# A change to a kernel

A Trainium2 kernel in raw Bass. Each change is traced through the code before it is run; then its result is given, and at the end why.

## The inputs

From the reference program:

~~~python
kernel_name = 'mk_adaln_ffn_d1_seqx_r4_7a4c13'
~~~

The reference program's inputs, by name, type and shape:

~~~text
x: float32 [32, 256, 256]
fside_BxSxS_0: float32 [32, 256, 256]
itok_B_0_5: int32 [32]
L0_cond_braak_embed: float32 [6, 256]
L0_ffn_norm_w: float32 [256]
L0_ffn_w1: float32 [1024, 256]
L0_ffn_w3: float32 [1024, 256]
L0_ffn_w2: float32 [256, 1024]
L0_ffn_gate_w: float32 [8, 256]
L0_ffn_a1: float32 [8, 16, 256]
L0_ffn_b1: float32 [8, 1024, 16]
L0_ffn_a3: float32 [8, 16, 256]
L0_ffn_b3: float32 [8, 1024, 16]
L0_ffn_a2: float32 [8, 16, 1024]
L0_ffn_b2: float32 [8, 256, 16]
~~~

## The kernel

This version passes the check below. Parts that the changes do not touch are left out, as marked.

~~~python
from contextlib import ExitStack
import concourse.bass as bass
from concourse import mybir
from concourse.alu_op_type import AluOpType as ALU
F32 = mybir.dt.float32
F32R = mybir.dt.float32r
BF16 = mybir.dt.bfloat16
I32 = mybir.dt.int32
ACT = mybir.ActivationFunctionType
AXIS = mybir.AxisListType
P = 128
BATCH, S, D = 32, 256, 256
F, E, R = 1024, 8, 16
STAGES = 6
ER = E * R
SC = S // P
DC = D // P
FC = F // P
TILE = 512
KT = TILE // P
TILES = BATCH * S // TILE
COLS = BATCH * SC
SCALING = 32.0 / 16.0
EPS = 1e-06
RING = 4
# ... lines 26 to 31 stand in the diff
    with ctx:
        def sem(name):
            return ctx.enter_context(nc.semaphore(name))
        def sems(name, n):
            return [sem(f"{name}{k}") for k in range(n)]
        def sb(stack, name, shape, dt=F32):
            return stack.enter_context(nc.sbuf_tensor(name, shape, dt))
        bank = [ctx.enter_context(nc.psum_tensor(f"bank{k}", [P, 512], F32)) for k in range(8)]
        t_scratch = nc.dram_tensor("t_scratch", [BATCH * P, DC * S], F32, kind="Internal").ap()
        hot_scratch = nc.dram_tensor("hot_scratch", [2, E, COLS, P], BF16, kind="Internal").ap()
        scale_scratch = nc.dram_tensor("scale_scratch", [2, COLS, P], F32, kind="Internal").ap()
        sb(ctx, "pad_w", [P, 352])
        ident = sb(ctx, "ident", [P, P])
        def split(name, shape, stack=ctx, gaps=(0, 0)):
            parts = []
# ... lines 47 to 61 left out
        stage_id = sb(ctx, "stage_id", [STAGES, 1])
# ... lines 63 to 84 left out
        bias = sb(ctx, "bias", [P, SC, BATCH])
# ... lines 86 to 90 left out
        early = ExitStack()
        w1_in = sb(early, "w1_in", [P, FC, D])
        w3_in = sb(early, "w3_in", [P, FC, D])
        w2_in = sb(early, "w2_in", [P, DC, F])
        b1_in = sb(early, "b1_in", [P, E, FC * R])
        b3_in = sb(early, "b3_in", [P, E, FC * R])
        b1_by_j = sb(early, "b1_by_j", [P, FC, E, R])
        b3_by_j = sb(early, "b3_by_j", [P, FC, E, R])
        a1_in = sb(early, "a1_in", [ER, D])
        a3_in = sb(early, "a3_in", [ER, D])
        a2_in = sb(early, "a2_in", [ER, F])
        b2_in = sb(early, "b2_in", [P, DC, E, R])
        x_in = [sb(early, f"x_in{k}", [P, SC, D]) for k in range(RING)]
        kv = [sb(early, f"kv{k}", [P, SC, D]) for k in range(RING)]
        q = [sb(early, f"q{k}", [P, SC, D]) for k in range(2)]
        qT = [split(f"qT{k}", [P, DC * S], early) for k in range(2)]
        kT = [split(f"kT{k}", [P, DC * S], early, ((8, 16), (24, 32))[k]) for k in range(2)]
        sb(early, "pad_kT", [P, 48])
        prob = [sb(early, f"prob{k}", [P, SC, S]) for k in range(2)]
        value = [split(f"value{k}", [P, SC, D], early) for k in range(2)]
        probT = [split(f"probT{k}", [P, SC * S], early, ((16, 16), (32, 48))[k]) for k in range(2)]
# ... lines 112 to 117 stand in the diff
        stage_hot = sb(early, "stage_hot", [STAGES, BATCH])
        early.close()
        late = ctx
        t_in = [sb(late, f"t_in{k}", [P, 2, DC, S]) for k in range(2)]
        t_hi = [sb(late, f"t_hi{k}", [P, DC, TILE], F32R) for k in range(2)]
        t_lo = [sb(late, f"t_lo{k}", [P, DC, TILE], F32R) for k in range(2)]
        mask1 = [sb(late, f"mask1_{k}", [ER, TILE], BF16) for k in range(2)]
        mask_d = [sb(late, f"mask_d{k}", [ER, TILE], BF16) for k in range(2)]
        rho = [sb(late, f"rho{k}", [P, TILE]) for k in range(2)]
        rstd = [sb(late, f"rstd{k}", [P, TILE]) for k in range(2)]
        v_full = [sb(late, f"v_full{k}", [ER, TILE]) for k in range(4)]
        v_hi = [sb(late, f"v_hi{k}", [ER, TILE], F32R) for k in range(4)]
        v_lo = [sb(late, f"v_lo{k}", [ER, TILE], F32R) for k in range(4)]
        silu_a = [sb(late, f"silu_a{k}", [P, TILE]) for k in range(2)]
# ... lines 132 to 149 left out
        embed_loaded = sem("embed_loaded")
        gate_loaded = sem("gate_loaded")
        a13_loaded = sem("a13_loaded")
        w1_loaded = sem("w1_loaded")
        w1_rest_loaded = sem("w1_rest_loaded")
        w3_loaded = sem("w3_loaded")
        w2_loaded = sem("w2_loaded")
        a2_loaded = sem("a2_loaded")
        b2_loaded = sem("b2_loaded")
        b_loaded = sem("b_loaded")
        stage_ready = sem("stage_ready")
        gate_wT_ready = sem("gate_wT_ready")
        gate_w_copied = sem("gate_w_copied")
        b_ordered = sem("b_ordered")
        wT_ready = sem("wT_ready")
        w_hi_ready = sem("w_hi_ready")
# ... lines 166 to 175 stand in the diff
        qT_hi_ready = sem("qT_hi_ready")
        kT_hi_ready = sem("kT_hi_ready")
        qkT_lo_ready = sem("qkT_lo_ready")
        scores_ready = sem("scores_ready")
        max_ready = sem("max_ready")
        prob_ready = sem("prob_ready")
        value_hi_ready = sem("value_hi_ready")
        value_lo_ready = sem("value_lo_ready")
        probT_ready = sem("probT_ready")
        probT_hi_ready = sem("probT_hi_ready")
        probT_lo_ready = sem("probT_lo_ready")
        o_ready = sem("o_ready")
        oT_copied = sem("oT_copied")
        gate_placed = sem("gate_placed")
# ... lines 190 to 239 left out
        def f32(ap):
            return ap.bitcast(F32)
# ... lines 242 to 279 left out
        B_STEPS = range(3, 5)
        A13_JOB, W1_JOB, W3_JOB = 0, 1, 5
        B_LOADS, GATE_LOADS, A13_LOADS, B2_LOADS = 2, 2, 2, 2
        ROUTE_STEP = JOB_STEPS[-1] + 1
        TILE_LOADS = 16 * 5
        def jobs_of(c):
            first = HEAD_JOBS + JOBS_PER_STEP * c
            return range(first, min(first + JOBS_PER_STEP, JOBS))
        qT_bank, kT_bank, score_bank, probT_bank, o_bank, gate_bank, row_bank, bias_bank = bank
        w_bank = bank[6:8]
        EXTRA_JOB = 3
        def job_bank(n):
            return gate_bank if n == EXTRA_JOB else w_bank[n % 2]
        GATE_STRIDE = P + E
        DVE_BIAS = 4
# ... lines 295 to 300 stand in the diff
        def v_order(c):
            return (0, 2, 1, 3) if c == 0 else (0, 1, 2, 3)
        def v_count(c, k):
            return 4 * c + v_order(c).index(k) + 1
        def chunk_no(c, j=0):
            return FC * c + j
        def s_at(c, j):
            k = chunk_no(c, j) % S_RING
            return s_hi[k], s_lo[k]
        def by_half(ap):
            return ap.rearrange("p b d s -> p d b s")
        def of_tile(ap):
            return ap.rearrange("p d (b s) -> p d b s", b=2)
        h1_bank, h3_bank = (bank[0], bank[2]), (bank[1], bank[3])
        y_bank, sa_bank, ba_bank = (bank[4], bank[5]), bank[6], bank[7]
# ... lines 316 to 327 stand in the diff
                if c >= RING:
                    sp.wait_ge(value_lo_ready, c - RING + 1)
                sp.dma_start(kv[c % RING][:, :, :], side_rows[bass.ds(SC * c, SC)].rearrange("k p d -> p k d")
                             ).then_inc(kv_loaded[c % RING], 16)
            def store(c):
                sp.wait_ge(oT_copied, c + 1)
                sp.dma_start(t_scratch[bass.ds(P * c, P), :].rearrange("p (n s) -> p n s", s=P).rearrange(
                             "p (d h) s -> p d h s", d=DC), oT[c % 2][:, :, :, 0:P]
                             ).then_inc(t_stored[c % 2], 16)
            def store_rows(r):
                sp.wait_ge(rows_copied, r + 1)
                cols = bass.ds(GCOLS * r, GCOLS)
                sp.dma_start(hot_scratch[:, :, cols].rearrange("w e c n -> (w e) c n"), hot_rows[:, :]
                             ).then_inc(rows_stored, 16)
                sp.dma_start(scale_scratch[:, cols], scale_rows[:, :]).then_inc(rows_stored, 16)
            def step(c):
                if 5 <= c + 3 < BATCH:
                    load_kv(c + 3)
                if c + 4 < BATCH:
# ... lines 347 to 350 left out
            sp.dma_start(a1_in[:, :], a1.rearrange("e r d -> (e r) d")).then_inc(a13_loaded, 16)
            sp.dma_start(a3_in[:, :], a3.rearrange("e r d -> (e r) d")).then_inc(a13_loaded, 16)
# ... lines 353 to 355 left out
            sp.dma_start(w1_in[:, 0:FC // 2], w1_rows[:, 0:FC // 2]).then_inc(w1_loaded, 16)
            load_xs(2)
            sp.dma_start(w1_in[:, FC // 2:FC], w1_rows[:, FC // 2:FC]).then_inc(w1_rest_loaded, 16)
            load_kv(2)
            sp.dma_start(w3_in[:, :, :], w3.rearrange("(p j) d -> p j d", j=FC)).then_inc(w3_loaded, 16)
# ... lines 361 to 363 left out
            sp.dma_start(w2_in[:, :, :], w2.rearrange("(c p) f -> p c f", p=P)).then_inc(w2_loaded, 16)
            sp.dma_start(b1_in[:, :, :], b1.rearrange("e (p j) r -> p e (j r)", j=FC)).then_inc(b_loaded, 16)
            load_kv(4)
            sp.dma_start(b3_in[:, :, :], b3.rearrange("e (p j) r -> p e (j r)", j=FC)).then_inc(b_loaded, 16)
            sp.dma_start(a2_in[:, :], a2.rearrange("e r f -> (e r) f")).then_inc(a2_loaded, 16)
            for c in range(DC):
                sp.dma_start(b2_in[:, c], b2[:, c * P:(c + 1) * P, :].rearrange("e p r -> p e r")
# ... lines 371 to 373 left out
            def load_t(c):
                par = c % 2
                sp.dma_start(t_in[par][:, :, :, :].rearrange("p b c s -> p b (c s)"),
                             t_seqs[bass.ds(2 * c, 2)].rearrange("b p n -> p b n")
                             ).then_inc(tile_loaded[par], 16)
            def load_masks(c):
                par, cols = c % 2, bass.ds(KT * c, KT)
                for w, dst in enumerate((mask1, mask_d)):
                    rows = hot_scratch[w, :, cols].rearrange("e k n -> e (k n)").unsqueeze(1)
                    sp.dma_start(dst[par][:, :], rows.to_broadcast([E, R, TILE])).then_inc(tile_loaded[par], 16)
            def load_scales(c):
                par, cols = c % 2, bass.ds(KT * c, KT)
                for w, dst in enumerate((rho, rstd)):
                    row = scale_scratch[w, cols].rearrange("k n -> (k n)")
                    sp.dma_start(dst[par][:, :], row.partition_broadcast(P)).then_inc(tile_loaded[par], 16)
            def load_tile(c):
                sp.wait_ge(z_lo_ready, c - 1)
                sp.wait_ge(t_lo_ready, c - 1)
                load_t(c)
                sp.wait_ge(rows_stored, 32 * (c // 2 + 1))
                load_masks(c)
                load_scales(c)
            def load_tile_part(k):
                c = k // 3
                if k == 0:
                    sp.wait_ge(wT_ready, JOBS)
                    for p in range(2):
                        sp.wait_ge(t_stored[p], 32)
                    load_t(c)
                    store_rows(0)
                if k == 1:
                    sp.wait_ge(rows_stored, 32)
# ... lines 406 to 414 left out
            def load_x(c):
                sp.dma_start(x_out[c % 2][:, :, :],
                             x_rows[bass.ds(KT * c, KT)].rearrange("k p d -> p k d")
                             ).then_inc(x_loaded[c % 2], 16)
            def store_out(c):
                half = KT // 2
                for ready, k in ((out_a_ready, 0), (out_b_ready, half)):
                    sp.wait_ge(ready, c + 1)
                    sp.dma_start(out_rows[bass.ds(KT * c + k, half)].rearrange("k p d -> p k d"),
                                 x_out[c % 2][:, k:k + half, :]).then_inc(out_stored[c % 2], 16)
            def last_store_out(c):
                for k in range(KT):
                    sp.wait_ge(out_block_ready, k + 1)
                    sp.dma_start(out_rows[KT * c + k], x_out[c % 2][:, k, :]).then_inc(out_stored[c % 2], 16)
            def stored(c):
                sp.wait_ge(out_stored[c % 2], 32 * (c // 2 + 1))
            for c in range(ROWS_STEP, BATCH):
# ... lines 432 to 434 left out
            store(BATCH - 1)
            for k in range(2):
                sp.wait_ge(t_stored[k], 16 * BATCH // 2)
            sp.wait_ge(gate_ready, BATCH)
# ... lines 439 to 447 left out
            store_rows(1)
            for c in range(1, TILES - 1):
                tile(c, routes=c in ROUTE_TILES)
            store_out(TILES - 2)
            last_store_out(TILES - 1)
            stored(TILES - 2)
            sp.wait_ge(out_stored[(TILES - 1) % 2], 32 * (TILES // 2 - 1) + 16 * KT)
        @block.gpsimd
        def _(pool):
            nc.gpsimd.memset(ident[:, :], 0.0).then_inc(const_ready, 1)
            pool.wait_ge(const_ready, 1)
            nc.gpsimd.affine_select(out=ident[:, :], in_=ident[:, :], compare_op=ALU.not_equal, fill=1.0,
                                    base=0, pattern=[[-1, P]], channel_multiplier=1).then_inc(const_ready, 1)
            nc.gpsimd.iota(rank_key[:, :], pattern=[[-1, E]], base=E, channel_multiplier=0,
# ... lines 462 to 476 stand in the diff
                last.then_inc(q_ready, 1)
            def place_gate(k):
                pool.wait_ge(gate_w_copied, 1)
                for dc in range(DC):
                    last = nc.gpsimd.tensor_copy(oT[k][:, dc, :, GATE],
                                                 gateT[:, dc, :].unsqueeze(1).to_broadcast([P, SC, E]))
                last.then_inc(gate_placed, 1)
            def step(c):
                if DVE_BIAS <= c + 2 < BATCH:
                    add_bias(c + 2)
                value_low(c)
                if c < 2:
                    place_gate(c)
            def t_low(c):
                pool.wait_ge(t_hi_ready, c + 1)
                for dc in range(DC):
                    last = nc.gpsimd.tensor_tensor(t_lo[c % 2][:, dc].rearrange("p (b s) -> p b s", b=2),
                                                   t_in[c % 2][:, :, dc],
# ... lines 495 to 500 stand in the diff
                    t_low(0)
                if c in B_STEPS:
                    src, dst = ((b1_in, b1_by_j), (b3_in, b3_by_j))[c - B_STEPS[0]]
                    pool.wait_ge(b_loaded, 16 * B_LOADS)
                    nc.gpsimd.tensor_copy(dst[:, :, :, :].rearrange("p j e r -> p e j r"),
                                          src[:, :, :].rearrange("p e (j r) -> p e j r", j=FC)
                                          ).then_inc(b_ordered, 1)
            def v_low(c, k):
                pool.wait_ge(v_hi_ready, v_count(c, k))
                nc.gpsimd.tensor_tensor(v_lo[k][:, :], v_full[k][:, :], f32(v_hi[k][:, :]),
                                        ALU.subtract).then_inc(v_lo_ready, 1)
            def add_residual(c):
                half = x_out[c % 2][:, KT // 2:KT, :]
                pool.wait_ge(y_scaled_ready, c + 1)
                pool.wait_ge(x_loaded[c % 2], 16 * (c // 2 + 1))
                nc.gpsimd.tensor_tensor(half, y_scaled[:, :, :], half, ALU.add).then_inc(out_b_ready, 1)
# ... lines 517 to 519 left out
            def tile(c):
                for k in v_order(c):
                    v_low(c, k)
                add_residual(c - 1)
                t_low(c + 1)
            for c in range(1, TILES - 1):
                tile(c)
            for k in v_order(TILES - 1):
                v_low(TILES - 1, k)
            add_residual(TILES - 2)
        @block.scalar
        def _(act):
            def weight_high(n):
                act.wait_ge(wT_ready, n + 1)
                for col, cols, hi, lo, scale in jobs[n][1]:
# ... lines 535 to 542 stand in the diff
                nc.scalar.activation(kT[0][0][:, :], kT_bank[:, :], ACT.Copy).then_inc(kT_hi_ready, 1)
                act.wait_ge(qkT_ready, 1)
                nc.scalar.activation(qT[0][0][:, :], qT_bank[:, :], ACT.Copy).then_inc(qT_hi_ready, 1)
            def value_high(c):
                act.wait_ge(kv_loaded[c % RING], 16 * (c // RING + 1))
                nc.scalar.activation(value[c % 2][0][:, :, :], kv[c % RING][:, :, :], ACT.Copy
                                     ).then_inc(value_hi_ready, 1)
            def exp(c):
                act.wait_ge(max_ready, c + 1)
                for h in range(SC):
                    last = nc.scalar.activation(prob[c % 2][:, h, :], score_bank[:, h * S:(h + 1) * S], ACT.Exp,
                                                bias=neg_max[c % 2][:, h:h + 1],
                                                accum_out=row_sum[:, SC * c + h:SC * c + h + 1])
                last.then_inc(prob_ready, 1)
            def probT_high(c):
                act.wait_ge(probT_ready, c + 1)
                nc.scalar.activation(probT[c % 2][0][:, :], probT_bank[:, :], ACT.Copy).then_inc(probT_hi_ready, 1)
            def copy_oT(c):
                act.wait_ge(o_ready, c + 1)
                if c >= 2:
                    act.wait_ge(t_stored[c % 2], 16 * (c // 2))
                nc.scalar.activation(oT[c % 2][:, :, :, 0:P].rearrange("p d h s -> p (d h) s"),
                                     o_bank[:, :].rearrange("p (n s) -> p n s", s=P), ACT.Copy).then_inc(oT_copied, 1)
            def exp_gap(r):
                act.wait_ge(gap_ready, r + 1)
                nc.scalar.activation(scales[:, 0, :], g_t[:, :], ACT.Exp).then_inc(rho_ready, 1)
            def copy_rows(r, src, first=False):
                act.wait_ge(rows_ready, r + 1)
                if not first:
                    act.wait_ge(rows_stored, 32 * r)
                nc.scalar.activation(hot_rows[:, :], src[:, 0:P], ACT.Copy)
                nc.scalar.activation(scale_rows[:, :], src[0:2 * GCOLS, P:2 * P], ACT.Copy).then_inc(rows_copied, 1)
            def copy_gate():
                act.wait_ge(gate_wT_ready, 1)
                for c in range(DC):
# ... lines 578 to 583 stand in the diff
                if c + 1 < BATCH:
                    qk_high(c + 1)
                if jobs_here and c > 0:
                    weight_high(jobs_of(c)[0])
                if c != 1:
                    exp(c)
                value_high(c)
                if c == 0:
                    copy_gate()
                if c >= 1:
                    copy_oT(c - 1)
# ... lines 595 to 600 stand in the diff
            act.dma_start(embed_in[:, :], embed).then_inc(embed_loaded, 16)
            act.dma_start(nw[:, :], norm_w.rearrange("(c p) -> p c", p=P),
                          allow_slow_non_contiguous=True).then_inc(gate_loaded, 16)
            act.dma_start(gate_in[:, :], gate_w).then_inc(gate_loaded, 16)
            first_qk_high()
            act.wait_ge(gate_loaded, 16 * GATE_LOADS)
            for n in range(HEAD_JOBS):
                weight_high(n)
            for c in range(ROWS_STEP):
                step(c, c in JOB_STEPS)
                if c == ROUTE_STEP + 7:
                    exp_gap(0)
            def t_high(c):
                act.wait_ge(t_scaled_ready, c + 1)
                nc.scalar.activation(of_tile(t_hi[c % 2][:, :, :]), by_half(t_in[c % 2][:, :, :, :]), ACT.Copy
                                     ).then_inc(t_hi_ready, 1)
            def v_high(c, k):
                act.wait_ge(v_ready, v_count(c, k))
                nc.scalar.activation(v_hi[k][:, :], v_full[k][:, :], ACT.Copy).then_inc(v_hi_ready, 1)
# ... lines 620 to 625 left out
            def down_high(c, j):
# ... lines 627 to 630 left out
                nc.scalar.activation(br_hi[j % 2][:, :], act_br[j % 2][:, :], ACT.Copy).then_inc(br_hi_ready, 1)
# ... lines 632 to 634 left out
                nc.scalar.activation(s_at(c, j)[0][:, :], act_s[j % 2][:, :], ACT.Copy).then_inc(s_hi_ready, 1)
            def z_high(c):
                act.wait_ge(z_ready, c + 1)
                nc.scalar.activation(z_hi[:, :], z_a[:, :], ACT.Copy).then_inc(z_hi_ready, 1)
            def last_z_high(c):
                for h in range(2):
                    act.wait_ge(z_ready, c + h + 1)
                    cols = slice(h * TILE // 2, (h + 1) * TILE // 2)
                    nc.scalar.activation(z_hi[:, cols], z_a[:, cols], ACT.Copy).then_inc(z_hi_ready, 1)
            def scale_y(c):
                act.wait_ge(y_ready, 2 * c + 2)
                act.wait_ge(rt_ready, c + 1)
                for k in range(KT // 2, KT):
                    last = nc.scalar.activation(y_scaled[:, k - KT // 2, :], y_bank[1][:, (k % 2) * D:(k % 2 + 1) * D],
                                                ACT.Copy, scale=rt[c % 2][:, k:k + 1])
                last.then_inc(y_scaled_ready, 1)
            def act_tile(c, first=False, last=False, routes=False):
                v_high(c, v_order(c)[0])
                v_high(c, v_order(c)[1])
                if first:
                    copy_oT(BATCH - 1)
# ... lines 656 to 680 left out
            def first_t_high(dc):
                act.wait_ge(t_scaled_ready, 1)
                last = nc.scalar.activation(t_hi[0][:, dc].rearrange("p (b s) -> p b s", b=2), t_in[0][:, :, dc],
                                            ACT.Copy)
# ... lines 685 to 687 left out
            for c in range(ROWS_STEP, BATCH):
# ... lines 689 to 697 left out
        def _(dve):
# ... lines 699 to 703 left out
            nc.vector.tensor_scalar(stage_hot[:, :], itok_f[:, :], stage_id[:, 0:1], None, ALU.is_equal
                                    ).then_inc(stage_ready, 1)
            dve.wait_ge(bias_ready, 1)
            nc.vector.tensor_copy(bias[:, :, :].rearrange("p h b -> p (h b)"), bias_bank[:, 0:SC * BATCH]
                                  ).then_inc(bias_copied, 1)
            dve.wait_ge(bias_copied, 1)
            def weight_low(n):
                dve.wait_ge(w_hi_ready, n + 1)
                for col, cols, hi, lo, scale in jobs[n][1]:
                    last = nc.vector.scalar_tensor_tensor(lo, job_bank(n)[:, col:col + cols], scale, f32(hi),
                                                          ALU.mult, ALU.subtract)
                last.then_inc(w_lo_ready, 1)
            def add_first_bias(c):
                if c >= 2:
                    dve.wait_ge(qkT_ready, c - 1)
                dve.wait_ge(xs_loaded[c], 16)
                for h in range(SC):
                    last = nc.vector.tensor_scalar(q[c % 2][:, h, :], x_in[c][:, h, :], bias[:, h, c:c + 1], None, ALU.add)
# ... lines 722 to 730 stand in the diff
            def first_qk_low():
                dve.wait_ge(kT_hi_ready, 1)
                nc.vector.tensor_tensor(kT[0][1][:, :], kT_bank[:, :], f32(kT[0][0][:, :]), ALU.subtract
                                        ).then_inc(kT_lo_ready, 1)
                dve.wait_ge(qT_hi_ready, 1)
                nc.vector.tensor_tensor(qT[0][1][:, :], qT_bank[:, :], f32(qT[0][0][:, :]), ALU.subtract
                                        ).then_inc(qkT_lo_ready, 1)
            def row_max(c):
                dve.wait_ge(scores_ready, c + 1)
                nc.vector.tensor_reduce(neg_max[c % 2][:, :], score_bank[:, :].rearrange("p (h t) -> p h t", h=SC),
                                        AXIS.X, ALU.max, negate=True).then_inc(max_ready, 1)
            def probT_low(c):
                dve.wait_ge(probT_hi_ready, c + 1)
                nc.vector.tensor_tensor(probT[c % 2][1][:, :], probT_bank[:, :], f32(probT[c % 2][0][:, :]),
                                        ALU.subtract).then_inc(probT_lo_ready, 1)
# ... lines 746 to 758 left out
            def bcast(ap):
                return ap.unsqueeze(2).to_broadcast([P, GCOLS, E])
            rank = rank_key[:, :].unsqueeze(1).to_broadcast([P, GCOLS, E])
# ... lines 762 to 768 left out
            def route_copy(r):
# ... lines 770 to 775 left out
                link(r, 2, nc.vector.tensor_tensor(g_z[:, :], mean_sq[:, cols], g_eps[:, :], ALU.add))
# ... lines 777 to 779 left out
            def route_rest(r):
                link(r, 8, nc.vector.scalar_tensor_tensor(g_logits[:, :, :], g_hot1[:, :, :], -3.0e38,
                                                          g_logits[:, :, :], ALU.mult, ALU.add))
# ... lines 783 to 785 left out
            def route_hots(r, first=False):
# ... lines 787 to 789 left out
                link(r, 15, nc.vector.tensor_tensor(hots[:, 1].rearrange("p e c -> p c e"), g_hot2[:, :, :], g_hot1[:, :, :], ALU.subtract))
# ... lines 791 to 797 left out
            def newton(r, n):
# ... lines 799 to 802 left out
                link(r, 20 + 3 * n, nc.vector.scalar_tensor_tensor(target, g_t[:, :], 1.5, g_y[:, :],
                                                                   ALU.add, ALU.mult))
            def rsqrt_seed(r):
                y_bits, z_bits = g_y[:, :].bitcast(I32), g_z[:, :].bitcast(I32)
                link(r, 16, nc.vector.tensor_scalar(y_bits, z_bits, 1, None, ALU.logical_shift_right))
                link(r, 17, nc.vector.tensor_scalar(y_bits, y_bits, -1.0, RSQRT_SEED, ALU.mult, ALU.add))
# ... lines 809 to 812 left out
            def route_gap(r):
                link(r, 27, nc.vector.tensor_tensor(g_t[:, :], g_top2[:, :], g_top1[:, :], ALU.subtract))
                nc.vector.tensor_tensor(g_t[:, :], g_t[:, :], scales[:, 1], ALU.mult).then_inc(gap_ready, 1)
            def route_weight(r):
                dve.wait_ge(rho_ready, r + 1)
                link(r, 28, nc.vector.tensor_scalar(g_y[:, :], scales[:, 0], 1.0, None, ALU.add))
# ... lines 819 to 857 left out
                    wait_tile(0, buffer_used=False)
                    scale_t(0, 0)
                if c == T0_STEPS[1]:
                    scale_t(0, 1)
                    load_weight(0, buffer_used=False)
            def step(c, jobs_here=False):
                if c != 1:
                    row_max(c)
                if c + 1 < BATCH:
                    qk_low(c + 1)
                if c == 1:
                    add_first_bias(c + 2)
                if jobs_here and c > 0:
                    weight_low(jobs_of(c)[0])
                if c >= 2:
# ... lines 873 to 878 stand in the diff
                if jobs_here and c == 0:
                    weight_low(jobs_of(c)[0])
                if jobs_here and len(jobs_of(c)) == 2:
                    weight_low(jobs_of(c)[1])
                beside(c)
            add_first_bias(0)
            first_qk_low()
            add_first_bias(1)
            for n in range(HEAD_JOBS):
                weight_low(n)
            def mask_u(c, first=False):
                dve.wait_ge(u_ready, c + 1)
                if first:
                    dve.wait_ge(value_lo_ready, BATCH)
# ... lines 893 to 903 left out
            def second_act(c, j):
# ... lines 905 to 914 left out
                nc.vector.tensor_tensor(act_s[j % 2][:, :], act_a[j % 2][:, :], act_br[j % 2][:, :], ALU.add
                                        ).then_inc(act_s_ready, 1)
            def down_low(c, j, last=False):
                n = chunk_no(c, j)
                dve.wait_ge(br_hi_ready, n + 1)
                low = nc.vector.tensor_tensor(br_lo[j % 2][:, :], act_br[j % 2][:, :], f32(br_hi[j % 2][:, :]),
                                              ALU.subtract)
# ... lines 922 to 924 left out
                hi, lo = s_at(c, j)
                nc.vector.tensor_tensor(lo[:, :], act_s[j % 2][:, :], f32(hi[:, :]), ALU.subtract
                                        ).then_inc(down_in_ready, 1)
            def last_mask_z(c):
# ... lines 929 to 932 left out
                for h, cols in enumerate(halves):
# ... lines 934 to 937 left out
                    nc.vector.tensor_tensor(z_a[:, cols], z_a[:, cols], z_b[:, cols], ALU.add).then_inc(z_ready, 1)
                for h, cols in enumerate(halves):
                    dve.wait_ge(z_hi_ready, c + h + 1)
                    nc.vector.tensor_tensor(z_lo[:, cols], z_a[:, cols], f32(z_hi[:, cols]), ALU.subtract
                                            ).then_inc(z_lo_ready, 1)
            def mask_z(c):
# ... lines 944 to 949 left out
                nc.vector.tensor_tensor(z_a[:, :], z_a[:, :], z_b[:, :], ALU.add).then_inc(z_ready, 1)
                dve.wait_ge(z_hi_ready, n)
                nc.vector.tensor_tensor(z_lo[:, :], z_a[:, :], f32(z_hi[:, :]), ALU.subtract).then_inc(z_lo_ready, 1)
            def add_residual(c, half, ready):
                dve.wait_ge(y_ready, 2 * c + half + 1)
                dve.wait_ge(x_loaded[c % 2], 16 * (c // 2 + 1))
                for h in range(KT // 2):
                    k = half * KT // 2 + h
                    last = nc.vector.scalar_tensor_tensor(x_out[c % 2][:, k, :], y_bank[half][:, h * D:(h + 1) * D],
                                                          rt[c % 2][:, k:k + 1], x_out[c % 2][:, k, :],
                                                          ALU.mult, ALU.add)
                last.then_inc(ready, 1)
            def last_add_residual(c):
                dve.wait_ge(x_loaded[c % 2], 16 * (c // 2 + 1))
                for k in range(KT):
                    dve.wait_ge(y_ready, 2 * c + k // 2 + 1)
                    nc.vector.scalar_tensor_tensor(x_out[c % 2][:, k, :], y_bank[k // 2][:, k % 2 * D:(k % 2 + 1) * D],
                                                   rt[c % 2][:, k:k + 1], x_out[c % 2][:, k, :],
                                                   ALU.mult, ALU.add).then_inc(out_block_ready, 1)
            def dve_tile(c, first=False, last=False, routes=False):
                mask_u(c, first)
                if first:
                    keep_gate(BATCH - 2)
# ... lines 973 to 976 left out
                for j in range(1, FC):
# ... lines 978 to 981 left out
                    if j == 1 and first:
                        keep_gate(BATCH - 1)
# ... lines 984 to 1000 left out
                    if j == 4 and first:
                        for k in range(2):
                            dve.wait_ge(t_stored[k], 16 * BATCH // 2)
            for c in range(BATCH):
# ... lines 1005 to 1013 left out
        def _(pe):
# ... lines 1015 to 1028 left out
            pe.wait_ge(embed_loaded, 16)
            pe.wait_ge(stage_ready, 2)
            for h in range(SC):
                last = nc.tensor.matmul(bias_bank[:, h * BATCH:(h + 1) * BATCH], embed_in[:, h * P:(h + 1) * P],
                                        stage_hot[:, :], start=True, stop=True)
            last.then_inc(bias_ready, 1)
            keep_clock(3)
            def weight_job(n):
# ... lines 1037 to 1047 left out
                if n == W2_JOB:
                    pe.wait_ge(w2_loaded, 16)
                if n == A2_JOB:
                    pe.wait_ge(a2_loaded, 16)
                if n == B2_JOB:
                    pe.wait_ge(b2_loaded, 16 * B2_LOADS)
                if n >= 2 and n != EXTRA_JOB:
                    pe.wait_ge(w_lo_ready, n - 1)
                for col, cols, src, rows in jobs[n][0]:
                    last = nc.tensor.transpose(job_bank(n)[0:P, col:col + cols], src, ident[0:rows, 0:rows])
                last.then_inc(wT_ready, 1)
            def transpose_seq(src, dst):
                for dc in range(DC):
                    for h in range(SC):
                        last = nc.tensor.transpose(dst[:, dc * S + h * P:dc * S + (h + 1) * P],
# ... lines 1063 to 1070 stand in the diff
                pe.wait_ge(kv_loaded[0], 16)
                transpose_seq(kv[0], kT_bank).then_inc(kT_ready, 1)
                for h, ready in enumerate((q_half_ready, q_ready)):
                    pe.wait_ge(ready, 1)
                    for dc in range(DC):
                        last = nc.tensor.transpose(qT_bank[:, dc * S + h * P:dc * S + (h + 1) * P],
                                                   q[0][:, h, dc * P:(dc + 1) * P], ident[:, :])
                last.then_inc(qkT_ready, 1)
            def scores(c):
                pe.wait_ge(qkT_lo_ready, c + 1)
                for h in range(SC):
                    for dc in range(DC):
                        last = product(score_bank[:, h * S:(h + 1) * S],
                                       at(qT[c % 2], ALL, slice(dc * S + h * P, dc * S + (h + 1) * P)),
                                       at(kT[c % 2], ALL, slice(dc * S, (dc + 1) * S)), dc == 0, dc == DC - 1)
                last.then_inc(scores_ready, 1)
            def first_scores():
                pe.wait_ge(kT_lo_ready, 1)
                pe.wait_ge(qT_hi_ready, 1)
                dst = [score_bank[:, h * S:(h + 1) * S] for h in range(SC)]
                qs = [[at(qT[0], ALL, slice(dc * S + h * P, dc * S + (h + 1) * P)) for dc in range(DC)] for h in range(SC)]
                ks = [at(kT[0], ALL, slice(dc * S, (dc + 1) * S)) for dc in range(DC)]
# ... lines 1093 to 1103 left out
            def transpose_prob(c):
                pe.wait_ge(prob_ready, c + 1)
                for tc in range(SC):
                    for h in range(SC):
                        last = nc.tensor.transpose(probT_bank[:, tc * S + h * P:tc * S + (h + 1) * P],
                                                   prob[c % 2][:, h, tc * P:(tc + 1) * P], ident[:, :])
                last.then_inc(probT_ready, 1)
            def attend(c):
                pe.wait_ge(value_lo_ready, c + 1)
                pe.wait_ge(probT_lo_ready, c + 1)
                for dc in range(DC):
                    for tc in range(SC):
                        last = product(o_bank[:, dc * S:(dc + 1) * S],
                                       at(value[c % 2], ALL, tc, slice(dc * P, (dc + 1) * P)),
                                       at(probT[c % 2], ALL, slice(tc * S, (tc + 1) * S)), tc == 0, tc == SC - 1)
# ... lines 1119 to 1125 left out
                for h in range(SC):
                    for dc in range(DC):
                        last = nc.tensor.matmul(gate_bank[:, h * GATE_STRIDE:(h + 1) * GATE_STRIDE],
                                                oT[c % 2][:, dc, h, 0:P], oT[c % 2][:, dc, h, 0:GATE.stop],
                                                start=(dc == 0), stop=(dc == DC - 1))
                last.then_inc(gate_ready, 1)
            def transpose_rows(r, dst):
                pe.wait_ge(rho_ready, r + 1)
                nc.tensor.transpose(dst[:, 0:P], hots[:, :, :, :].rearrange("p w e c -> p (w e c)"), ident[:, :])
                nc.tensor.transpose(dst[0:2 * GCOLS, P:2 * P], scales[:, :, :].rearrange("p w c -> p (w c)"),
                                    ident[:, :]).then_inc(rows_ready, 1)
            def transpose_gate():
                pe.wait_ge(gate_loaded, 16 * GATE_LOADS)
                for c in range(DC):
# ... lines 1140 to 1145 stand in the diff
                else:
                    scores(c)
                if c + 1 < BATCH:
                    transpose_qk(c + 1)
                if jobs_here:
                    weight_job(jobs_of(c)[0])
# ... lines 1152 to 1161 stand in the diff
                if jobs_here and c > 0 and len(jobs_of(c)) == 2:
                    weight_job(jobs_of(c)[1])
            first_transpose_qk()
            for n in range(HEAD_JOBS):
                weight_job(n)
            for c in range(ROWS_STEP):
                step(c, c in JOB_STEPS)
            pe.wait_ge(w_lo_ready, JOBS)
            transpose_rows(0, row_bank)
            for c in range(ROWS_STEP, BATCH):
                step(c)
            def low_rank(c):
                pe.wait_ge(t_lo_ready, c + 1)
                for w, dst in ((0, h1_bank[0]), (1, h3_bank[0])):
# ... lines 1176 to 1206 left out
            def last_down_z(c, j):
                (hi, lo), (s_high, s_low) = at(a2T, ALL, j), at(s_at(c, j), ALL, ALL)
                pe.wait_ge(last_br_ready, 1)
                product(ba_bank[:, :], (hi, lo), (br_hi[j % 2][:, :], br_lo[j % 2][:, :]), False, True
                        ).then_inc(z_in_ready, 1)
                pe.wait_ge(s_hi_ready, chunk_no(c, j) + 1)
                nc.tensor.matmul(sa_bank[:, :], hi, s_high, start=False, stop=False)
                nc.tensor.matmul(sa_bank[:, :], lo, s_high, start=False, stop=False)
                pe.wait_ge(down_in_ready, chunk_no(c, j) + 1)
                nc.tensor.matmul(sa_bank[:, :], hi, s_low, start=False, stop=True).then_inc(sa_ready, 1)
# ... lines 1217 to 1233 left out
            def pe_tile(c, first=False, last=False, routes=False, routed=False):
# ... lines 1235 to 1240 left out
                if first:
                    gate(BATCH - 2)
                    attend(BATCH - 1)
# ... lines 1244 to 1247 left out
                for j in range(1, FC):
# ... lines 1249 to 1256 left out
                    if j == 1 and first:
                        gate(BATCH - 1)
# ... lines 1259 to 1262 left out
                    if j == 2 and first:
                        pe.wait_ge(gate_read, BATCH)
# ... lines 1265 to 1285 left out
def kernel(**inputs):
# ... lines 1287 to 1295 left out
    args.append(nc.dram_tensor("out_0", (BATCH, S, D), F32, kind="ExternalOutput").ap())
# ... lines 1297 to 1299 left out
~~~

## The check

Each version is built for the chip and then run in the instruction-level simulator with its race detector on. The run must end, and the outputs must be finite and agree with the reference within bounds. A version can fail by a data race, a semaphore race, a deadlock, NaN or inf, wrong values, a read of memory that it has not written, or a refusal by the build. The simulator fills memory that was never written with NaN and refuses most reads of bytes that still belong to an earlier tile.

## Change 1, to the kernel above

~~~diff
--- before.py
+++ after.py
@@ -26,6 +26,9 @@
 S_RING = 3
 GROUP = 4
 GCOLS = GROUP * SC
+BLK = 32
+BLOCKS = S // BLK
+FIRST_TURNED = 5
 RSQRT_SEED = float(0x5F3759DF)
 def adaln_moe_ffn(nc, x, side, itok, embed, norm_w, w1, w3, w2, gate_w, a1, b1, a3, b3, a2, b2, out):
     ctx = ExitStack()
@@ -112,6 +115,8 @@
         sb(early, "pad_probT", [P, 16])
         oT = [sb(early, f"oT{k}", [P, DC, SC, O_STRIDE]) for k in range(2)]
         gram_diag = sb(early, "gram_diag", [P, SC, P])
+        bias_rep = sb(early, "bias_rep", [P, BLOCKS, BATCH])
+        embed_rep = sb(early, "embed_rep", [STAGES, BLOCKS, P])
         embed_in = sb(early, "embed_in", [STAGES, S])
         itok_in = sb(early, "itok_in", [STAGES, BATCH], I32)
         itok_f = sb(early, "itok_f", [STAGES, BATCH])
@@ -166,10 +171,14 @@
         w_lo_ready = sem("w_lo_ready")
         bias_ready = sem("bias_ready")
         bias_copied = sem("bias_copied")
+        embed_spread = sem("embed_spread")
+        bias_rep_ready = sem("bias_rep_ready")
+        bias_rep_copied = sem("bias_rep_copied")
         xs_loaded = sems("xs_loaded", RING)
         kv_loaded = sems("kv_loaded", RING)
         q_half_ready = sem("q_half_ready")
         q_ready = sem("q_ready")
+        q_turned = sem("q_turned")
         kT_ready = sem("kT_ready")
         kT_lo_ready = sem("kT_lo_ready")
         qkT_ready = sem("qkT_ready")
@@ -295,6 +304,18 @@
         ROWS_STEP = ROUTE_STEP + 10
         TILE_STEPS = range(ROWS_STEP + 1, ROWS_STEP + 7)
         T0_STEPS = range(27, 29)
+        def xs_count(c):
+            plain = sum(k % RING == c % RING for k in range(min(c + 1, FIRST_TURNED)))
+            turned = sum(k % RING == c % RING for k in range(FIRST_TURNED, c + 1))
+            return 16 * (plain + P // BLK * turned)
+        def turned_no(c):
+            return c - FIRST_TURNED + 1
+        def as_blocks(ap):
+            return ap.rearrange("p h d -> p (h d)")
+        def blocks_of(ap):
+            return as_blocks(ap).rearrange("p (j c b) -> p j c b", c=DC, j=BLOCKS)
+        def in_blocks(ap):
+            return ap.rearrange("p (c b j) -> p j c b", c=DC, j=BLOCKS)
         def group_in(c):
             return c // 2 + 1
         ROUTE_TILES = range(0, TILES - 2, 2)
@@ -316,12 +337,20 @@
         @block.sync
         def _(sp):
             x_rows = x.rearrange("b (h p) d -> (b h) p d", p=P)
+            x_blocks = x.rearrange("b (s j) (c g a) -> b g s (j c) a", s=BLK, c=DC, a=BLK)
             side_rows = side.rearrange("b (h p) d -> (b h) p d", p=P)
             t_seqs = t_scratch.rearrange("(b p) n -> b p n", p=P)
             out_rows = out.rearrange("b (h p) d -> (b h) p d", p=P)
             def load_xs(c):
                 if c >= RING:
                     sp.wait_ge(q_ready, c - RING + 1)
+                if c >= FIRST_TURNED:
+                    if c - RING >= FIRST_TURNED:
+                        sp.wait_ge(q_turned, turned_no(c - RING))
+                    for g in range(P // BLK):
+                        sp.dma_start(x_in[c % RING][g * BLK:(g + 1) * BLK].rearrange("p h (n a) -> p (h n) a", a=BLK),
+                                     x_blocks[c, g]).then_inc(xs_loaded[c % RING], 16)
+                    return
                 sp.dma_start(x_in[c % RING][:, :, :], x_rows[bass.ds(SC * c, SC)].rearrange("k p d -> p k d")
                              ).then_inc(xs_loaded[c % RING], 16)
             def load_kv(c):
@@ -462,15 +491,29 @@
                            allow_small_or_imprecise_dtypes=True).then_inc(const_ready, 1)
             nc.gpsimd.iota(stage_id[:, :], pattern=[[0, 1]], base=0, channel_multiplier=1,
                            allow_small_or_imprecise_dtypes=True).then_inc(const_ready, 1)
+            def spread_embed():
+                pool.wait_ge(embed_loaded, 16)
+                nc.gpsimd.tensor_copy(embed_rep[:, :, :].rearrange("k j (g b) -> k j g b", b=BLK),
+                                      embed_in[:, :].rearrange("k (b j) -> k j b", j=BLOCKS).unsqueeze(2).to_broadcast(
+                                          [STAGES, BLOCKS, P // BLK, BLK])).then_inc(embed_spread, 1)
             def value_low(c):
                 pool.wait_ge(value_hi_ready, c + 1)
                 hi, lo = value[c % 2]
                 nc.gpsimd.tensor_tensor(lo[:, :, :], kv[c % RING][:, :, :], f32(hi[:, :, :]), ALU.subtract
                                         ).then_inc(value_lo_ready, 1)
+            def add_block_bias(c):
+                pool.wait_ge(bias_rep_copied, 1)
+                pool.wait_ge(xs_loaded[c % RING], xs_count(c))
+                blocks = as_blocks(x_in[c % RING][:, :, :]).rearrange("p (j n) -> p j n", j=BLOCKS)
+                rows = bias_rep[:, :, c].unsqueeze(2).to_broadcast([P, BLOCKS, DC * BLK])
+                nc.gpsimd.tensor_tensor(blocks, blocks, rows, ALU.add).then_inc(q_ready, 1)
             def add_bias(c):
+                if c >= FIRST_TURNED:
+                    add_block_bias(c)
+                    return
                 pool.wait_ge(q_ready, c)
                 pool.wait_ge(qkT_ready, c - 1)
-                pool.wait_ge(xs_loaded[c % RING], 16 * (c // RING + 1))
+                pool.wait_ge(xs_loaded[c % RING], xs_count(c))
                 for h in range(SC):
                     last = nc.gpsimd.tensor_scalar(q[c % 2][:, h, :], x_in[c % RING][:, h, :],
                                                    bias[:, h, c:c + 1], None, ALU.add)
@@ -495,6 +538,7 @@
                                                    f32(t_hi[c % 2][:, dc]).rearrange("p (b s) -> p b s", b=2),
                                                    ALU.subtract)
                 last.then_inc(t_lo_ready, 1)
+            spread_embed()
             for c in range(BATCH):
                 step(c)
                 if c == T0_STEPS[-1] + 2:
@@ -535,8 +579,14 @@
                     last = nc.scalar.activation(hi, job_bank(n)[:, col:col + cols], ACT.Copy, scale=scale)
                 last.then_inc(w_hi_ready, 1)
             def qk_high(c):
-                act.wait_ge(qkT_ready, c + 1)
-                nc.scalar.activation(qT[c % 2][0][:, :], qT_bank[:, :], ACT.Copy).then_inc(qT_hi_ready, 1)
+                if c >= FIRST_TURNED:
+                    act.wait_ge(q_turned, turned_no(c))
+                    nc.scalar.activation(in_blocks(qT[c % 2][0][:, :]), blocks_of(q[c % 2][:, :, :]), ACT.Copy
+                                         ).then_inc(qT_hi_ready, 1)
+                    act.wait_ge(qkT_ready, c + 1)
+                else:
+                    act.wait_ge(qkT_ready, c + 1)
+                    nc.scalar.activation(qT[c % 2][0][:, :], qT_bank[:, :], ACT.Copy).then_inc(qT_hi_ready, 1)
                 nc.scalar.activation(kT[c % 2][0][:, :], kT_bank[:, :], ACT.Copy).then_inc(kT_hi_ready, 1)
             def first_qk_high():
                 act.wait_ge(kT_ready, 1)
@@ -578,6 +628,10 @@
                     last = nc.scalar.activation(gateT[:, c, :], o_bank[:, c * E:(c + 1) * E], ACT.Copy,
                                                 scale=nw_at(c))
                 last.then_inc(gate_w_copied, 1)
+            def copy_bias_rep():
+                act.wait_ge(bias_rep_ready, 1)
+                nc.scalar.activation(bias_rep[:, :, :].rearrange("p j b -> p (j b)"), o_bank[:, S:S + BLOCKS * BATCH],
+                                     ACT.Copy).then_inc(bias_rep_copied, 1)
             def step(c, jobs_here=False):
                 if c == 1:
                     exp(c)
@@ -595,6 +649,8 @@
                 probT_high(c)
                 if jobs_here and c == 0:
                     weight_high(jobs_of(c)[0])
+                if c == 0:
+                    copy_bias_rep()
                 if jobs_here and len(jobs_of(c)) == 2:
                     weight_high(jobs_of(c)[1])
             act.dma_start(itok_in[:, :], itok.partition_broadcast(STAGES)).then_inc(itok_loaded, 16)
@@ -722,9 +778,19 @@
                     if c == 0 and h == 0:
                         last.then_inc(q_half_ready, 1)
                 last.then_inc(q_ready, 1)
+            def turn_q(c):
+                dve.wait_ge(q_ready, c + 1)
+                dve.wait_ge(qkT_ready, c - 1)
+                nc.vector.transpose(as_blocks(q[c % 2][:, :, :]), as_blocks(x_in[c % RING][:, :, :])
+                                    ).then_inc(q_turned, 1)
             def qk_low(c):
                 dve.wait_ge(qT_hi_ready, c + 1)
-                nc.vector.tensor_tensor(qT[c % 2][1][:, :], qT_bank[:, :], f32(qT[c % 2][0][:, :]), ALU.subtract)
+                hi, lo = qT[c % 2]
+                if c >= FIRST_TURNED:
+                    nc.vector.tensor_tensor(in_blocks(lo[:, :]), blocks_of(q[c % 2][:, :, :]), f32(in_blocks(hi[:, :])),
+                                            ALU.subtract)
+                else:
+                    nc.vector.tensor_tensor(lo[:, :], qT_bank[:, :], f32(hi[:, :]), ALU.subtract)
                 dve.wait_ge(kT_hi_ready, c + 1)
                 nc.vector.tensor_tensor(kT[c % 2][1][:, :], kT_bank[:, :], f32(kT[c % 2][0][:, :]), ALU.subtract
                                         ).then_inc(qkT_lo_ready, 1)
@@ -873,6 +939,8 @@
                     keep_gate(c - 2)
                 if c == 0:
                     add_first_bias(c + 2)
+                if FIRST_TURNED <= c + 2 < BATCH:
+                    turn_q(c + 2)
                 probT_low(c)
                 if c == 0:
                     row_max(1)
@@ -1063,8 +1131,9 @@
                                                    src[:, h, dc * P:(dc + 1) * P], ident[:, :])
                 return last
             def transpose_qk(c):
-                pe.wait_ge(q_ready, c + 1)
-                transpose_seq(q[c % 2], qT_bank)
+                if c < FIRST_TURNED:
+                    pe.wait_ge(q_ready, c + 1)
+                    transpose_seq(q[c % 2], qT_bank)
                 pe.wait_ge(kv_loaded[c % RING], 16 * (c // RING + 1))
                 transpose_seq(kv[c % RING], kT_bank).then_inc(qkT_ready, 1)
             def first_transpose_qk():
@@ -1140,6 +1209,12 @@
                     last = nc.tensor.transpose(o_bank[:, c * E:(c + 1) * E], gate_in[:, c * P:(c + 1) * P],
                                                ident[0:E, 0:E])
                 last.then_inc(gate_wT_ready, 1)
+            def place_bias():
+                pe.wait_ge(embed_spread, 1)
+                for j in range(BLOCKS):
+                    last = nc.tensor.matmul(o_bank[:, S + j * BATCH:S + (j + 1) * BATCH], embed_rep[:, j], stage_hot[:, :],
+                                            start=True, stop=True)
+                last.then_inc(bias_rep_ready, 1)
             def step(c, jobs_here=False):
                 if c == 0:
                     first_scores()
@@ -1152,10 +1227,12 @@
                 if jobs_here and c == 0:
                     weight_job(jobs_of(c)[1])
                     transpose_gate()
+                    place_bias()
                 if c >= 2:
                     gate(c - 2, first=c == 2)
                 if c == 1:
                     pe.wait_ge(gate_w_copied, 1)
+                    pe.wait_ge(bias_rep_copied, 1)
                 if c >= 1:
                     attend(c - 1)
                 transpose_prob(c)
~~~

### Trace

1. Hunks in order.
   - Constants: BLK=32, BLOCKS=8, FIRST_TURNED=5.
   - SBUF: `bias_rep` [128,8,32] and `embed_rep` [6,8,128] in `early`.
   - Semaphores: `embed_spread`, `bias_rep_ready`, `bias_rep_copied`, `q_turned`.
   - Helpers: `xs_count`, `turned_no`, `as_blocks`, `blocks_of`, `in_blocks`.
   - SP: four block loads of `x_in` for c>=5.
   - Pool: `spread_embed`, `add_block_bias` in place on `x_in`, new count in `add_bias`.
   - ACT: `qk_high` reads `q` instead of `qT_bank` for c>=5; `copy_bias_rep` reads `o_bank[:, 256:512]`.
   - DVE: `turn_q` transposes `x_in` to `q`; `qk_low` reads `q`.
   - PE: no q transpose for c>=5; `place_bias` writes `o_bank[:, 256:512]`; one more wait at c==1.

2. Layout of the load. `x_blocks[c, g]` has shape [s=32, (j c)=16, a=32]. The j stride is 256 and c is 2 steps of 128, so (j c) merges. The destination, 32 partitions, is [32,16,32]. Hence x_in[32g+s, j, c, a] = x[8s+j, 128c+32g+a]. All 128 partitions and 512 elements are covered by four DMAs.

3. Layout of the turn. The Trainium skill's VectorE page says its transpose works on independent 32x32 blocks. So q[32g+a, j, c, s] = x[8s+j, 128c+32g+a]. With p=32g+a this is feature 128c+p, row 8s+j. `in_blocks` addresses column 256c+8b+j of `qT`, which is row 8b+j in half c. With b=s that matches the slices `dc * S + h * P` used by `scores`. Values agree. The operands of `turn_q` are both SBUF fp32 [128,512], both sides multiples of 32.

4. Bias layout. `embed_rep[k, j, g, b] = embed_in[k, 8b+j]`. `place_bias` gives output row p=32g+s, column 256+32j+batch, equal to the bias of row 8s+j. The last column is 256+7*32+32=512, inside one bank. `bias_rep[:, :, c]` is broadcast over DC*BLK=64, matching n=64 in `blocks`. The first read of `embed_rep` follows `embed_spread`; `stage_hot` was already waited on by `pe.wait_ge(stage_ready, 2)`. `bias_rep` is first read after `bias_rep_copied`.

5. Load counts. Slot 0: c=0,4 give 32, and c=8 gives 96. Slot 1: c=1 gives 16, c=5 gives 80, c=9 gives 144. Slot 3 at c=31: one plain load and seven turned loads (7,11,...,31), 16+448=464. Each is the sum of all DMAs issued on that slot, so the four in flight are all required. Could load 5 overtake load 1 in the count? It waits `q_ready >= 2`, and the bias add for c=1 has waited for load 1. Closed.

6. Reuse of `x_in`. Load 5 replaces c=1, read before `q_ready` 2. Load 8 replaces c=4, read before `q_ready` 5. Load 9 replaces c=5, where the last reader is DVE; `sp.wait_ge(q_turned, turned_no(5))` is 1. Load 31 replaces 27: `q_turned >= 23`. Pool increments `q_ready` alone from c=4 on, after a wait for 4, so `dve.wait_ge(q_ready, 6)` for c=5 needs Pool's block add. Ordered.

7. Reuse of `q`. `turn_q(5)` overwrites `q[1]` of c=3 and waits `qkT_ready >= 4`, the transpose of c=3. `turn_q(7)` overwrites c=5: ACT read it before `qT_hi_ready` 6, which DVE waited on in `qk_low(5)`, and DVE's own read came before `qkT_lo_ready` 6, which PE's `scores(5)` waits on before it raises `scores_ready` to 6, and `row_max(5)` waits for that ahead of the turn. The DVE read of `q` in `qk_low(c)` after the turn is ordered by `qT_hi_ready`, since ACT waited on `q_turned`; it does not rest on queue order.

8. Does moving ACT's q copy ahead of `act.wait_ge(qkT_ready, c + 1)` let it overwrite `qT[c % 2]` while PE still reads c-2? For c=5, `qk_high(5)` runs in ACT step 4. Step 3 contained `exp(3)`, which waits `max_ready >= 4`; DVE's `row_max(3)` waits `scores_ready >= 4`. So scores(3) has finished. The low half is written by DVE after `row_max(c-1)`. Closed by `act.wait_ge(max_ready, c + 1)`. `kT_bank` still waits through `scores(c-1)` for `qkT_lo_ready`.

9. Cycles. DVE step c waits in `turn_q(c+2)` for Pool's step c add, which comes before `value_low(c)` and needs a load of SP step c-2, and for `qkT_ready` c+1 from PE step c-1. In step 0 PE waits `embed_spread`, which Pool issues before its loop. ACT's `copy_bias_rep` follows `place_bias`, and PE's step 1 waits for it. No cycle appears in the printed lines. Some SP step lines are left out.

10. Now `o_bank` in step 0. PE runs `transpose_gate()`, whose last transpose does `last.then_inc(gate_wT_ready, 1)`, then at once `place_bias()`. The latter waits only `pe.wait_ge(embed_spread, 1)`, a Pool event long past. Its eight matmuls write columns 256 to 511 on all 128 partitions. ACT in step 0 runs `copy_gate()`: `act.wait_ge(gate_wT_ready, 1)`, then two activations reading `o_bank[:, c * E:(c + 1) * E]`, columns 0 to 15.

11. Are those two ordered by anything? `gate_w_copied` is the only signal that ACT's reads are over, and PE waits on it in step 1, after `place_bias`. ACT's start needs only `gate_wT_ready`, raised before the matmuls. So PE writes and ACT reads of the same bank, in all four quadrants, may run together. The bytes are disjoint, but the Trainium skill's PSUM page says two engines on one bank and quadrant collide even at disjoint columns, and asks for guards by bank. Fp32 columns cannot save it: 512 of them are one 2 KiB bank.

12. Could ACT be late enough always? ACT reaches `copy_gate` after `exp(0)` and `value_high(0)`; PE reaches `transpose_gate` after a later weight job. Neither bounds the other, and an ACT already waiting would start precisely as the first of eight matmuls is issued. The later pair is sound: `copy_bias_rep` waits `bias_rep_ready`, and `attend(0)` waits `bias_rep_copied`.

13. Space. The two tensors add 1024+4096 bytes in `early`, whose region the `late` tensors share. The totals depend on omitted allocations and cannot be formed.

14. Weighing. Layout, counts and buffer reuse for the turned path close. The open fault is the unordered use of `o_bank` by `place_bias` and `copy_gate`, met in step 0 before any turned sequence. The forecast is a PSUM bank conflict, with some doubt as to whether disjoint columns are reported.

Verdict before the run: it fails with a data race (chance of passing: 36 in 100).

### Result

The version failed with a data race.

~~~text
PsumBankConflict: PSUM bank conflict (core 0): Activation READ(bank4) and the earlier PE WRITE(bank4) both use PSUM bank 4, partitions 0-31, and nothing orders them: the earlier instruction is PE instruction #61 and engine Activation is only synchronized with PE instructions through #53.
Prior Instruction I-6552 :  PE Matmult out=[dt.float32@bank4_set+480:[[512, 128], [1, 32]]] in=[dt.float32@stage_hot_set:[[32, 6], [1, 32]], dt.float32@embed_rep_set+896:[[1024, 6], [1, 128]]] start_tensor_calc=True stop_tensor_calc=True tile_size=(32, 128) tile_position=(0, 0)  update:S[bias_rep_ready]++1
Current Instruction I-1019 : ACT Activation wait:S[gate_wT_ready]>=1 out=[dt.float32@gateT_set:[[16, 128], [1, 8]]] in=[dt.float32@bank4_set:[[512, 128], [1, 8]], 0, dt.float32@nw_set:[[2, 128], [1, 1]], 0] func=ActivationFunctionType.Copy 
~~~

## Trying a fix

Steps 10 to 12 found it. Bank 4 is `o_bank`; PE #61 is the j = 7 matmul of `place_bias` (480 = 256 + 7*32), and the Activation read is the c = 0 copy of `copy_gate`. `gate_w_copied` must precede the matmuls.

~~~diff
--- before.py
+++ after.py
@@ -1211,4 +1211,5 @@
                 last.then_inc(gate_wT_ready, 1)
             def place_bias():
+                pe.wait_ge(gate_w_copied, 1)
                 pe.wait_ge(embed_spread, 1)
                 for j in range(BLOCKS):
~~~

`gate_w_copied` rises with the last copy of `copy_gate`, so all eight matmuls follow both reads. ACT reaches that copy before `probT_high(0)` and needs only earlier PE work, `qkT_ready` 2 and `gate_wT_ready`, so no cycle is seen. Left-out lines, the space total and the turned sequences, which this run may not have reached, keep some doubt. Chance of passing: 82 in 100.

The patched version passed the check.

The run confirms that waiting for `gate_w_copied` before `place_bias` removes the conflict, and that the turned path checks as built; no chip ran it. The patch cures the fault and gives up the overlap of the matmuls with `copy_gate`. Making `copy_gate` wait for `bias_rep_ready` would also order them. The forecast says ACT "needs only earlier PE work"; `exp(0)` also needs `max_ready` from DVE, and `value_high(0)` needs `kv_loaded`. Neither waits for `place_bias`.

## Why change 1 failed

The deciding rule, from the Trainium skill's PSUM page, is that two engines' accesses to one bank and quadrant must be ordered, disjoint columns included.

Before the change, the next printed writer of `o_bank` was `attend(0)`, behind `pe.wait_ge(gate_w_copied, 1)`.

A chip is exposed too: the skill reports error 1004 and mostly wrong read data for such overlaps. Whether this timing overlaps there is not run.

The trace in hindsight. The forecast was right, and steps 10 and 11 decided it. Step 4 says "The last column is 256+7*32+32=512"; 512 is the exclusive end and the last column is 511, as step 10 has it. Step 11 says `gate_w_copied` is "the only signal that ACT's reads are over"; `bias_rep_copied`, raised later on ACT's in-order queue, implies it as well, though in the failing version PE waits on both only in step 1. Step 10's "long past" for `embed_spread` is a guess about timing. Step 9 rested partly on left-out SP lines and step 13 on left-out allocations. The result settles step 14's doubt: disjoint columns are reported. The patched version also leaves the turned path as traced and builds within space.

To carry over. When a change adds matmuls to unused columns of a PSUM bank after a semaphore has already released another engine to read that bank, check that the read also waits for the new writes or that the writes wait for the read.
